# A change to a kernel

A Trainium2 kernel in raw Bass. Each change is traced through the code before it is run; then its result is given, and at the end why.

## The inputs

From the reference program:

~~~python
kernel_name = 'mk_gps_d1_gnn_r8_e12f5e'
~~~

The reference program's inputs, by name, type and shape:

~~~text
x: float32 [1250, 512]
src: int32 [41250]
dst: int32 [41250]
L0_gnn_W_self: float32 [512, 512]
L0_gnn_W_neigh: float32 [512, 512]
L0_gnn_b: float32 [512]
L0_mix_W_qkv: float32 [1536, 512]
L0_mix_b_qkv: float32 [1536]
L0_mix_W_out: float32 [512, 512]
L0_mix_b_out: float32 [512]
L0_ffn_router_w1: float32 [128, 512]
L0_ffn_router_b1: float32 [128]
L0_ffn_router_w2: float32 [8, 128]
L0_ffn_router_b2: float32 [8]
L0_ffn_norm_s_w: float32 [512]
L0_ffn_norm_s_b: float32 [512]
L0_ffn_norm_t_w: float32 [512]
L0_ffn_norm_t_b: float32 [512]
L0_ffn_sp_in_w: float32 [4, 1536, 512]
L0_ffn_sp_in_b: float32 [4, 1536]
L0_ffn_sp_out_w: float32 [4, 512, 512]
L0_ffn_sp_out_b: float32 [4, 512]
L0_ffn_tq_w: float32 [4, 512, 512]
L0_ffn_tq_b: float32 [4, 512]
L0_ffn_tk_w: float32 [4, 512, 512]
L0_ffn_tk_b: float32 [4, 512]
L0_ffn_tv_w: float32 [4, 512, 512]
L0_ffn_tv_b: float32 [4, 512]
L0_ffn_tp_w: float32 [4, 512, 512]
L0_ffn_tp_b: float32 [4, 512]
L0_ffn_cross_in_w: float32 [1536, 512]
L0_ffn_cross_in_b: float32 [1536]
L0_ffn_cross_out_w: float32 [512, 512]
L0_ffn_cross_out_b: float32 [512]
L0_ffn_norm_mlp_w: float32 [512]
L0_ffn_norm_mlp_b: float32 [512]
L0_ffn_mlp_w1: float32 [2048, 512]
L0_ffn_mlp_b1: float32 [2048]
L0_ffn_mlp_w2: float32 [512, 2048]
L0_ffn_mlp_b2: float32 [512]
~~~

## The kernel

This version passes the check below. Parts that the changes do not touch are left out, as marked.

~~~python
import numpy as np
from contextlib import ExitStack
import concourse.bass as bass
from concourse import mybir
F32 = mybir.dt.float32
F32R = mybir.dt.float32r
F16 = mybir.dt.float16
BF16 = mybir.dt.bfloat16
I32 = mybir.dt.int32
ACT = mybir.ActivationFunctionType
ALU = mybir.AluOpType
AX = mybir.AxisListType
NODES, D, HEADS, EXPERTS = 1250, 512, 8, 4
HD = D // HEADS
SCALE = HD ** -0.5
TOK = 125
NT = NODES // TOK
FB = D // 128
NP = 418
TP = 3 * NP
# ... lines 21 to 23 left out
NCH = EDGES // (ET * CH)
EPC = ET * CH
WIN = 32
NW = 40
# ... lines 28 to 31 left out
EPS = 1e-5
MLPQ = 4
BLK = FB * 128
V_GNN, V_MIX, V_MIXO = 0, 4, 16
V_SW, V_SB, V_TW, V_TB = 20, 24, 28, 32
V_CIN, V_COUT, V_MW, V_MB, V_M1, V_M2, V_R1 = 36, 48, 52, 56, 60, 76, 80
NVEC = 81
PASSES = 12
MLP_ORDER = [("up", 0), ("up", 1), ("down", 0), ("up", 2), ("down", 1), ("up", 3), ("down", 2), ("down", 3)]
MLP_BLOCKS = [(kind, i, r) for kind, i in MLP_ORDER for r in range(4)]
# ... lines 42 to 48 stand in the diff
GROUPS = [(0, 500), (500, 500), (1000, 250)]
# ... lines 50 to 53 left out
def side_order():
    keys = lambda i: [("k", i, p) for p in range(3)]
    turns = lambda i: [("kt", i, b) for b in range(3)]
    rows = lambda kind, *ts: [(kind, t) for t in ts]
# ... lines 58 to 86 left out
SIDE_PLAN, SIDE_AT = side_plan()
# ... lines 88 to 92 left out
SUM_IN = {t: SIDE_AT["g", t, 2] + 1 for t in range(NT - 1)}
ROW_IN = {t: max(SUM_IN[t] + 1, SIDE_AT["r", t] + 3) for t in range(NT - 1)}
# ... lines 95 to 109 left out
    t0, nt = TB[b]
    return max(STEP_NO[n, i, h, x] for i in range(5) for x in range(blocks_in(n, i)) if t0 <= 2 * x + 1 and 2 * x < t0 + nt)
def first_use(n, h, b):
    t0, nt = TB[b]
# ... lines 114 to 161 left out
        before = order[:order.index(task)][-1:]
# ... lines 163 to 212 left out
SIDE, AT = plan_steps()
# ... lines 214 to 243 left out
ORDER = block_order()
NO = {name: k for k, name in enumerate(ORDER)}
W_MLP = len(ORDER)
def load_order():
    at = {name: g for g, name in WEIGHTS_AT}
    events = []
    for k, name in enumerate(ORDER):
        if k < NO["k", 0]:
            continue
        before = ORDER[k - 3]
        if name[0] in "kqv" and name[1] == 8 or name == ("out_t", 3):
            g = FIRST[8, 0] - 1
# ... lines 256 to 262 stand in the diff
    steps = []
# ... lines 264 to 278 left out
    held, banks, before, slot = {}, {}, {}, 0
# ... lines 280 to 297 left out
        before[entry] = list(dict.fromkeys(held[b] for b in use if b in held))
# ... lines 299 to 304 left out
def build(nc, A, out):
    ctx = ExitStack()
    with ctx:
        def sem(name):
            return ctx.enter_context(nc.semaphore(name))
        place = {"end": -(-nc.sbuf_base // 64) * 64}
        def sb(name, shape, dt, pos=None):
            pos = place["end"] if pos is None else pos
            size = 2 if dt in (F16, BF16) else 4
            for s in shape[1:]:
                size *= s
            place["end"] = pos + -(-size // 64) * 64
            assert place["end"] <= nc.sbuf_usable_end, name
            return nc.alloc_sbuf_tensor_at(name, shape, dt, offset=pos)
        ident = sb("ident", [128, 128], F32)
# ... lines 320 to 323 left out
        vecs = sb("vecs", [128, NVEC], F32)
        sp_vecs = sb("sp_vecs", [128, 16], F32)
        tp_vecs = sb("tp_vecs", [128, 16], F32)
        small = sb("small", [128, 8], F32)
# ... lines 328 to 333 left out
        xa_hi = sb("xa_hi", [128, FB, TP], F32R)
        xa_lo = sb("xa_lo", [128, FB, TP], F32R)
        xb_at = place["end"]
        xb_hi = sb("xb_hi", [128, FB, TP], F32R)
        xb_lo = sb("xb_lo", [128, FB, TP], F32R)
        feat_at = place["end"]
        feat = sb("feat", [128, FB, TP], F32)
# ... lines 341 to 343 left out
        tok_a = sb("tok_a", [TOK, NT, D], F32, work_at)
# ... lines 345 to 356 left out
        context = sb("context", [128, FB, 128], F32)
# ... lines 358 to 364 stand in the diff
        q_rows = sb("q_rows", [128, FB, D], F32, adj2_at)
# ... lines 366 to 368 left out
        set_hi = sb("set_hi", [128, FB, D], F32R, xb_at)
        set_lo = sb("set_lo", [128, FB, D], F32R)
        kept_at = place["end"]
        kept = sb("kept", [TOK, NT, D], F32)
# ... lines 373 to 396 left out
        win_no = sb("win_no", [128, NW], F32)
        chunk_i = sb("chunk_i", [128, 1], I32)
        chunk_f = sb("chunk_f", [128, 4], F32)
        inside = sb("inside", [NCH, 3, NW], F32)
        bounds_c = sb("bounds_c", [NW, 2], F32)
# ... lines 402 to 408 stand in the diff
        mean_col = sb("mean_col", [TOK, 1], F32)
# ... lines 410 to 420 left out
        o_plane = sb("o_plane", [128, 2, TP], F32R)
        share = sb("share", [64, 2, 2 * TOK], F32)
        max_part = sb("max_part", [TOK, QR, 2, 2, 5], F32)
        max_col = sb("max_col", [TOK, QR, 2, 33], F32)
# ... lines 425 to 430 stand in the diff
        wq_lo = sb("wq_lo", [128, FB, D], F32R)
        fold_out = sb("fold_out", [128, 2, D], F32)
        assert place["end"] <= feat_at
        oc_hi = sb("oc_hi", [128, FB, TP], F32R, xa_at)
        oc_lo = sb("oc_lo", [128, FB, TP], F32R)
# ... lines 436 to 459 left out
        ps = ctx.enter_context(nc.psum_tensor("ps", [128, 8, 512], F32))
        d_x1 = nc.dram_tensor("d_x1", [TOK, NT, D], F32, kind="Internal").ap()
        d_xn = nc.dram_tensor("d_xn", [TOK, NT, D], F32, kind="Internal").ap()
# ... lines 463 to 467 left out
        s_ld_x = [sem(f"s_ld_x{x}") for x in range(3)]
# ... lines 469 to 474 left out
        s_tr = sem("s_tr")
        s_tr_act = sem("s_tr_act")
        s_tr_dve = sem("s_tr_dve")
        s_ln = sem("s_ln")
        s_ln_sqrt = sem("s_ln_sqrt")
        s_ln_done = sem("s_ln_done")
        s_tmp = sem("s_tmp")
# ... lines 482 to 502 left out
        s_agg = sem("s_agg")
        s_degree = sem("s_degree")
# ... lines 505 to 510 stand in the diff
        s_xt_ld = sem("s_xt_ld")
        s_pool_mm = sem("s_pool_mm")
        s_route = sem("s_route")
# ... lines 514 to 576 left out
        s_acc = sem("s_acc")
# ... lines 578 to 584 stand in the diff
        def sum_bank(t):
            return 6 if t < 4 else 2 + 2 * (t % 3)
        def plane_of(n):
            if n < 4:
                return xb_hi[:, n, :], xb_lo[:, n, :]
# ... lines 590 to 599 left out
        def _(sp):
# ... lines 601 to 623 left out
            for t in range(NT):
# ... lines 625 to 637 stand in the diff
            expert_vec = lambda name, e: A[name][bass.ds(e, 1), :, :].rearrange("o p n -> (o p) n")
# ... lines 639 to 649 left out
            for what, *at in LOADS:
                if what == "w" and at[0] == "q" and at[1] >= 8:
                    k, x = NO["q", at[1]], at[1] - 8
# ... lines 653 to 655 left out
                    sp.dma_start(w_raw[:, k % 3, :].rearrange("p (c n) -> p c n", c=FB),
# ... lines 657 to 665 stand in the diff
                    sp.wait_ge(s_fold_act, at[0] + 1)
                    sp.dma_start(d_fold[at[0]], fold_out[:, at[0] % 2, :]).then_inc(s_fold_st[at[0] % 2], 16)
                if what == "xt":
                    sp.wait_ge(s_q, 20)
                    sp.wait_ge(s_xt_st, 32)
# ... lines 671 to 677 stand in the diff
                if n < 3:
# ... lines 679 to 682 left out
# ... lines 683 to 689 stand in the diff
# ... lines 690 to 706 left out
        def _(pool):
# ... lines 708 to 767 left out
            pool.tensor_tensor(row_mix[32:33, :], sum_row[32:33, :], f32(row_mix[32:33, :]), ALU.subtract).then_inc(s_row_mix, 1)
            for t in range(NT):
# ... lines 770 to 776 stand in the diff
                k = NO["fold", j]
                if j == 0:
                    pool.wait_ge(s_xt_st, 32)
                hi, lo = (wo_hi, wo_lo) if j < FB else (wq_hi, wq_lo)
# ... lines 781 to 785 left out
            def split_plane(n, p):
# ... lines 787 to 795 left out
                cols = slice(NP * p, NP * p + NP)
                hi, lo = plane_of(n)
                done = 6 * (n if n < 8 else n - 1) + 2 * p
# ... lines 799 to 808 stand in the diff
# ... lines 809 to 816 left out
# ... lines 817 to 822 stand in the diff
                    if what == "plane":
                        split_plane(*at)
                    elif at[0] == "fold":
# ... lines 826 to 864 left out
            for n in range(3, 8):
                split_mlp(n)
                for t in (2 * n - 6, 2 * n - 5):
# ... lines 868 to 870 left out
                    pool.tensor_tensor(tok_x[:, t, :], tok_x[:, t, :], x1_back[:, t % 4, :], ALU.add).then_inc(s_base, 1)
# ... lines 872 to 874 left out
        def _(act):
            wide = lambda b: ps[:, b:b + 3, 0:NP]
            flat = lambda ap: ap.rearrange("p (a n) -> p a n", a=3)
# ... lines 878 to 901 stand in the diff
                act.wait_ge(s_side, SIDE_NO[task])
                if what == "k":
                    i, p = at
                    cols = min(NP, NODES - NP * p)
                    act.wait_ge(s_ld_vec, 16)
                    ins = act.activation(mix_k[:, i % 2, NP * p:NP * p + cols], ps[:, bank, 0:cols], ACT.Identity,
                                         bias=vecs[:, V_MIX + i:V_MIX + i + 1])
                if what == "v":
                    ins = act.activation(mix_v[:, at[0], :], ps[0:TOK, bank, :], ACT.Copy)
                if what == "kt":
                    t0, nt = TB[at[1]]
# ... lines 913 to 941 left out
            for w in range(NW):
# ... lines 943 to 953 left out
                if w in KEY_MAX:
                    i = KEY_MAX[w]
                    act.wait_ge(s_kmax, i + 1)
# ... lines 957 to 969 stand in the diff
                col, bank = b0 + n % 4, BANKS["K", n, p][0]
                cols = slice(NP * p, NP * p + NP)
# ... lines 972 to 977 left out
            def key_copy(n, p):
                cols = slice(NP * p, NP * p + NP)
# ... lines 980 to 1014 left out
            def row_in(n, i):
                bank = BANKS["R", n, i][0]
                act.wait_ge(s_max_row, 5 * n + i + 1)
                for h, r in ((0, 64), (1, 0)):
                    ins = act.activation(q_row[h][r:r + 1, ring(n, i), :], ps[32 * h:32 * h + 1, bank, 0:2 * TOK], ACT.Copy, scale=-1.0)
                ins.then_inc(s_max_in, 1)
# ... lines 1021 to 1054 left out
            def second_out(task):
                what, *at = task
                if what == "K":
                    key_copy(*at)
# ... lines 1059 to 1066 stand in the diff
                    act.wait_ge(s_score, FIRST[8, 0])
                    for p in range(3):
                        cols = slice(NP * p, NP * p + NP)
                        act.activation(plane_of(7)[0][:, cols], feat[:, 3, cols], ACT.Copy).then_inc(s_last_hi, 1)
                    for j in range(FB - 1):
                        act.wait_ge(s_pj_add, j + 1)
                        act.activation(xa_hi[:, j, :], feat[:, j, :], ACT.Copy).then_inc(s_pj_a, 1)
                    for p in range(3):
                        cols = slice(NP * p, NP * p + NP)
                        act.wait_ge(s_pj_add, FB + p)
                        act.activation(xa_hi[:, 3, cols], feat[:, 3, cols], ACT.Copy).then_inc(s_pj_a, 1)
# ... lines 1078 to 1094 left out
                    value_hi(n, h, b)
# ... lines 1096 to 1101 stand in the diff
                    for task in SIDE[g]:
# ... lines 1103 to 1107 left out
            for p in range(3):
                act.activation(oc_hi[:, 3, NP * p:NP * p + NP], feat[:, 3, NP * p:NP * p + NP], ACT.Copy).then_inc(s_oc_hi, 1)
            def root(b):
                t0, nt = TB[b]
                act.wait_ge(s_end, 8 * b + 3)
                act.activation(end_r[:, 1, t0:t0 + nt], end_r[:, 0, t0:t0 + nt], ACT.Sqrt).then_inc(s_end_sqrt, 1)
# ... lines 1114 to 1129 left out
            for q in range(4 * MLPQ):
# ... lines 1131 to 1133 left out
                act.activation(flat(mlp_tmp[:, q % 2, :]), wide(3 * (q % 2)), ACT.Gelu,
                               bias=vecs[:, V_M1 + q:V_M1 + q + 1]).then_inc(s_gelu, 1)
        @block.vector
        def _(dve):
# ... lines 1138 to 1141 left out
            dve.memset(small[:, :], 0.0).then_inc(s_constv, 1)
            dve.wait_ge(s_const, 2)
            dve.tensor_copy(identb[:, :], ident[:, :]).then_inc(s_constv, 1)
            dve.wait_ge(s_const, 4)
            for half in range(2):
# ... lines 1147 to 1166 stand in the diff
                dve.tensor_tensor(h, q, q, ALU.mult).then_inc(s_ln, 1)
                dve.wait_ge(s_ln, 8 * n + 5)
                dve.tensor_tensor(h, h, v, ALU.mult).then_inc(s_ln, 1)
                dve.wait_ge(s_ln, 8 * n + 6)
                dve.tensor_scalar(h, h, -0.5, 1.5, ALU.mult, ALU.add).then_inc(s_ln, 1)
# ... lines 1172 to 1204 stand in the diff
                ins.then_inc(s_edge, 1)
# ... lines 1206 to 1247 left out
            dve.tensor_copy(small[:, 7:8], small[:, 5:6]).then_inc(s_hot_free, RING)
# ... lines 1249 to 1252 left out
            dve.wait_ge(s_row, 3)
# ... lines 1254 to 1261 stand in the diff
            def chunk_rows(w, p):
                n = dve.snap(count, min_val=0, max_val=NCH * NW)
                dve.wait_ge(s_hot_free, n + 1)
                for c in range(CH):
                    row = onehot[:, bass.ds((n % RING) * CH + c, 1), :].rearrange("p o n -> p (o n)")
                    low = low_t[:, bass.ds(p, 1), c:c + 1].rearrange("p o c -> p (o c)")
                    key = key_t[:, bass.ds(p, 1), c:c + 1].rearrange("p o c -> p (o c)")
# ... lines 1269 to 1277 left out
            def sum_in(t):
                bank = sum_bank(t)
                dve.wait_ge(s_agg, t + 1)
                dve.tensor_scalar(degree[:, t:t + 1], ps[0:TOK, bank, D // 2:D // 2 + 1], 1.0, None, ALU.max).then_inc(s_degree, 1)
                dve.wait_ge(s_degree, 2 * t + 1)
                dve.reciprocal(inv_deg[:, t:t + 1], degree[:, t:t + 1]).then_inc(s_degree, 1)
                dve.wait_ge(s_degree, 2 * t + 2)
                dve.wait_ge(s_side_out, SIDE_NO["s", t])
                here = near[:, t, :].rearrange("p (h n) -> p h n", h=2)
                dve.scalar_tensor_tensor(here, ps[0:TOK, bank:bank + 2, 0:D // 2], inv_deg[:, t:t + 1], here, ALU.mult, ALU.add)\
                    .then_inc(s_sum_in, 1)
            def row_in(t):
                dve.wait_ge(s_sum_in, t + 1)
                dve.wait_ge(s_kept, t + 1)
                dve.scalar_tensor_tensor(kept[:, t, :], near[:, t, :], 0.0, kept[:, t, :], ALU.max, ALU.add).then_inc(s_x1, 1)
                dve.wait_ge(s_x1, t + 1)
                return dve.bn_stats(ln_stats[:, t, :], kept[:, t, :])
            for w in range(NW):
                lo = dve.value_load(bounds_i[0:1, w:w + 1], min_val=0, max_val=NCH - 3)
                hi = dve.value_load(bounds_i[0:1, w + NW:w + NW + 1], min_val=3, max_val=NCH)
                if w in KEY_MAX:
                    i = KEY_MAX[w]
                    dve.wait_ge(s_side_out, SIDE_NO["k", i, 2])
                    dve.tensor_reduce(key_st[:, i, 0:1], mix_k[:, i % 2, 0:NODES], AX.X, ALU.max, negate=True).then_inc(s_kmax, 1)
# ... lines 1302 to 1308 left out
                for t in range(NT - 1):
                    if SUM_IN[t] == w:
                        sum_in(t)
                    if ROW_IN[t] == w:
# ... lines 1313 to 1363 stand in the diff
            dve.tensor_tensor(bo_parts[:, :, 1], sp_vecs[:, 12:16], f32(bo_parts[:, :, 0]), ALU.subtract).then_inc(s_bo, 1)
            HALF = [slice(0, 64), slice(64, 128)]
            def key_lo(n, p):
                bias, b0 = BIAS[n // 4]
                col, bank = b0 + n % 4, BANKS["K", n, p][0]
                cols = slice(NP * p, NP * p + NP)
# ... lines 1370 to 1387 left out
                dve.tensor_reduce(cq_bias[:, 0:FB], ps[:, BANKS["F", FB][0], 0:2 * FB].rearrange("p (j x) -> p j x", x=2),
                                  AX.X, ALU.add).then_inc(s_fold_bias, 1)
# ... lines 1390 to 1546 left out
            for kind, i in MLP_ORDER:
                if kind == "up":
                    for r in range(4):
# ... lines 1550 to 1557 left out
                        for t in (2 * q - 4, 2 * q - 3):
                            if 0 <= t < NT:
                                dve.wait_ge(s_ld_down, 16)
                                dve.wait_ge(s_base, t + 1)
                                dve.tensor_tensor(tok_x[:, t, :], tok_x[:, t, :], bias_down[:, :], ALU.add).then_inc(s_based, 1)
                else:
                    for t in range(NT):
# ... lines 1565 to 1567 left out
                        dve.tensor_tensor(tok_x[:, t, :], ps[0:TOK, 6 + t % 2, :], tok_x[:, t, :], ALU.add)\
# ... lines 1569 to 1586 stand in the diff
                    neighbours(*at)
# ... lines 1588 to 1660 left out
                if what == "s":
# ... lines 1662 to 1668 stand in the diff
                    pe.wait_ge(s_side_out, SIDE_NO["y", NT - 1] if t < 4 else len(SIDE_NO))
                    before = [x for x in range(t) if sum_bank(x) == bank]
                    if before:
                        pe.wait_ge(s_sum_in, before[-1] + 1)
                cols = slice(TOK * t - GROUPS[t // 4][0], TOK * t - GROUPS[t // 4][0] + TOK)
                for x in ((0, 1, 2, 3), (4, 5, 6), (7, 8, 9))[part]:
# ... lines 1675 to 1682 stand in the diff
                for c in range(CH):
                    ins = pe.transpose(ps[0:ET, x, c * NCH:(c + 1) * NCH], src[:, c * ET:(c + 1) * ET], ident[0:NCH, 0:NCH])
                ins.then_inc(s_edge_tr, 1)
            pe.wait_ge(s_edge, EDGE_INSIDE)
            for x in range(2):
                ins = pe.transpose(ps[0:NW, 2, 128 * x:128 * x + NCH], inside[:, x, :], ident[0:NCH, 0:NCH])
            ins.then_inc(s_edge_tr, 1)
            pe.wait_ge(s_edge, EDGE_BOUNDS)
            for x in range(2):
# ... lines 1692 to 1698 stand in the diff
            pe.reg_mov(count, 0)
            def chunk_counts(bank, first, last):
                n = pe.snap(count, min_val=0, max_val=NCH * NW)
# ... lines 1702 to 1710 left out
            for w in range(NW):
                lo = pe.value_load(bounds_i[0:1, w:w + 1], min_val=0, max_val=NCH - 3)
                hi = pe.value_load(bounds_i[0:1, w + NW:w + NW + 1], min_val=3, max_val=NCH)
# ... lines 1714 to 1719 left out
                with pe.Fori(lo + 1, hi - 1):
                    chunk_counts(w % 2, False, False)
                for task in SIDE_PLAN[w][2]:
# ... lines 1723 to 1744 stand in the diff
# ... lines 1745 to 1766 left out
            def linear(role, n, x_hi, x_lo, bank, first, width):
                pe.wait_ge(s_w_split, NO[role, n] + 1)
                for c in range(FB):
                    for y, (w, x) in enumerate(((w_hi, x_hi), (w_hi, x_lo), (w_lo, x_hi))):
# ... lines 1771 to 1773 left out
# ... lines 1774 to 1780 stand in the diff
                    pe.wait_ge(s_pj_lo, 4 + p)
                linear("k", n, xa_hi, xa_lo, BANKS["K", n, p][0], NP * p, NP).then_inc(s_k, 1)
            def queries(n, i):
                left(("Q", n, i))
                if n == 8 and i == 0:
                    pe.wait_ge(s_plane, 24)
                hi, lo = (xb_hi, xb_lo) if n >= 8 else (xa_hi, xa_lo)
                linear("q", n, hi, lo, BANKS["Q", n, i][0], 2 * TOK * i, 2 * TOK).then_inc(s_q, 1)
            def value_linear(n, p):
                left(("V", n, p))
                linear("v", n, xa_hi, xa_lo, BANKS["V", n, p][0], NP * p, NP).then_inc(s_v, 1)
# ... lines 1792 to 2007 left out
    rows = lambda w: np.ascontiguousarray(w).reshape(-1, 128, D)
# ... lines 2009 to 2044 left out
~~~

## The check

Each version is built for the chip and then run in the instruction-level simulator with its race detector on. The run must end, and the outputs must be finite and agree with the reference within bounds. A version can fail by a data race, a semaphore race, a deadlock, NaN or inf, wrong values, a read of memory that it has not written, or a refusal by the build. The simulator fills memory that was never written with NaN and refuses most reads of bytes that still belong to an earlier tile.

## Change 1, to the kernel above

~~~diff
--- before.py
+++ after.py
@@ -42,7 +42,7 @@
 def block_no(kind, i, r):
     return MLP_BLOCKS.index((kind, i, r))
 RING = 4
-ROUTE_STEPS = 10
+ROUTE_STEPS = 11
 EDGE_KEYS, EDGE_INSIDE, EDGE_BOUNDS, EDGE_DONE = 9, 21, 25, 28
 ROW = 64
 TB = [(0, 4), (4, 4), (8, 2)]
@@ -256,7 +256,7 @@
         else:
             g = max(at.get(before, -1), FIRST[8, 0] if k > NO["v", 8] else -1)
         events.append((g, k, ("w", *name)))
-    events += [(AT["F", x], 0, ("fold", x)) for x in range(FB)] + [(AT["Q", 3, 4], 0, ("xt",)), (0, 0, ("store",))]
+    events += [(AT["F", x], 0, ("fold", x)) for x in range(FB)] + [(AT["Q", 3, 4], 0, ("xt",)), (28, 0, ("store",)), (-1, NO["v", 0] + 0.5, ("rows",))]
     return [event[2] for event in sorted(events)]
 LOADS = load_order()
 def tensor_steps():
@@ -358,7 +358,7 @@
         row_gnn = sb("row_gnn", [128, D], F32R)
         ln_stats = sb("ln_stats", [TOK, NT, 6], F32)
         ln_mv = sb("ln_mv", [TOK, NT, 2], F32)
-        ln_r = sb("ln_r", [TOK, 4, NT], F32)
+        ln_r = sb("ln_r", [TOK, 4, 2, NT], F32)
         mix_v = sb("mix_v", [TOK, NT, D], F32, adj1_at)
         assert place["end"] <= adj1_at + 20480
         mix_k = sb("mix_k", [128, 2, NODES], F32, adj2_at)
@@ -402,7 +402,9 @@
         bounds_r = sb("bounds_r", [1, 2, NW], F32)
         assert place["end"] <= near_at + 4 * NT * (D - 128)
         tok_b = sb("tok_b", [TOK, NT, D], F32, tok_b_at)
-        norm_tmp = sb("norm_tmp", [128, 2, 4 * TOK], F32)
+        set_rows = sb("set_rows", [TOK, NT, D], F32)
+        norm_tmp = sb("norm_tmp", [128, 2, 4 * TOK], F32, feat_at)
+        pool_row = sb("pool_row", [1, D], F32)
         router_w1 = sb("router_w1", [128, FB, 128], F32)
         router_w2 = sb("router_w2", [128, 2 * EXPERTS], F32)
         router_b2 = sb("router_b2", [1, 2 * EXPERTS], F32)
@@ -425,6 +427,8 @@
         bo_parts = sb("bo_parts", [128, FB, 2], F32R)
         cq_bias = sb("cq_bias", [128, 2 * FB], F32)
         mask_turned = sb("mask_turned", [128, 3 * TOK], BF16)
+        xb_tmp = sb("xb_tmp", [128, 2, NODES // 2], F32)
+        z_feat = sb("z_feat", [128, FB, TP], F32, xb_at)
         wo_hi = sb("wo_hi", [128, FB, D], F32R, xb_at)
         wo_lo = sb("wo_lo", [128, FB, D], F32R)
         wq_hi = sb("wq_hi", [128, FB, D], F32R)
@@ -505,6 +509,12 @@
         s_sum_in = sem("s_sum_in")
         s_x1 = sem("s_x1")
         s_st = sem("s_st")
+        s_set_hi = sem("s_set_hi")
+        s_xb_pad = sem("s_xb_pad")
+        s_xb_lo = sem("s_xb_lo")
+        s_xb_hi = sem("s_xb_hi")
+        s_xb_tmp = sem("s_xb_tmp")
+        s_tok = sem("s_tok")
         s_st_xn = sem("s_st_xn")
         s_xn_back = sem("s_xn_back")
         s_xt_st = sem("s_xt_st")
@@ -578,7 +588,9 @@
         s_out = sem("s_out")
         f32 = lambda ap: ap.bitcast(F32)
         TR2 = 12
-        TRD = {0: 0, TR2: 12}
+        TR_BANK = (6, 7, 4, 1)
+        FIRST_ROWS = NT - 1
+        XB_AT = {3 + 3 * x: x for x in range(2 * FB)}
         BIAS = [(sp_vecs, 0), (tp_vecs, 0), (vecs, V_CIN)]
         def side_bank(task):
             return SIDE_BANK + SIDE_NO[task] % SIDE_BANKS
@@ -625,13 +637,16 @@
                 if t >= 2:
                     sp.wait_ge(s_kept, t - 1)
                 sp.dma_start(x_part[:, t % 2, :], x_dram[:, t, :]).then_inc(s_ld_xp[t % 2], 16)
-            sp.wait_ge(s_x1, NT)
+            sp.wait_ge(s_x1, 8)
             sp.dma_start(router_w1[:, :, :], A["router_w1"]).then_inc(s_ld_router, 16)
             sp.dma_start(router_w2[:, :], A["router_w2"]).then_inc(s_ld_router, 16)
             sp.dma_start(router_b2[:, :], A["router_b2"]).then_inc(s_ld_router, 16)
-            sp.dma_start(d_x1, kept[:, :, :]).then_inc(s_st, 16)
-            sp.wait_ge(s_ln_done, 2 * NT)
-            sp.dma_start(d_xn, tok_b[:, :, :]).then_inc(s_st_xn, 16)
+            for x in range(4):
+                sp.dma_start(d_x1[:, 2 * x:2 * x + 2, :], kept[:, 2 * x:2 * x + 2, :]).then_inc(s_st, 16)
+            sp.wait_ge(s_tok, 8)
+            sp.dma_start(d_xn[:, 0:8, :], tok_b[:, 0:8, :]).then_inc(s_st_xn, 16)
+            sp.wait_ge(s_x1, NT)
+            sp.dma_start(d_x1[:, 8:NT, :], kept[:, 8:NT, :]).then_inc(s_st, 16)
             sp.wait_ge(s_route, ROUTE_STEPS)
             e_sp = sp.value_load(route_i[0:1, 0:1], min_val=0, max_val=EXPERTS - 1)
             e_tp = sp.value_load(route_i[0:1, 1:2], min_val=0, max_val=EXPERTS - 1)
@@ -657,9 +672,14 @@
                                  d_fold[:, :, 128 * x:128 * x + 128].rearrange("c p n -> p c n")).then_inc(s_w_raw[k % 3], 16)
                 elif what == "w":
                     weights(NO[at[0], at[1]], block_for(*at))
+                if what == "rows":
+                    sp.wait_ge(s_tok, FIRST_ROWS)
+                    sp.wait_ge(s_ln_done, 2 * NT - 1)
+                    sp.dma_start(d_xn[:, 8:NT, :], tok_b[:, 8:NT, :]).then_inc(s_st_xn, 16)
                 if what == "store":
-                    sp.wait_ge(s_tr_act, 24)
-                    sp.wait_ge(s_tmp, 24)
+                    sp.wait_ge(s_xb_pad, 2)
+                    sp.wait_ge(s_xb_hi, 2 * FB)
+                    sp.wait_ge(s_xb_lo, 2 * FB)
                     sp.dma_start(d_xt[0], f32(xb_hi[:, :, :])).then_inc(s_xt_st, 16)
                     sp.dma_start(d_xt[1], f32(xb_lo[:, :, :])).then_inc(s_xt_st, 16)
                 if what == "fold":
@@ -671,7 +691,7 @@
                     sp.dma_start(f32(xa_hi[:, :, :]), d_xt[0]).then_inc(s_xt_ld, 16)
                     sp.dma_start(f32(xa_lo[:, :, :]), d_xt[1]).then_inc(s_xt_ld, 16)
             sp.wait_ge(s_q, 60)
-            sp.wait_ge(s_st_xn, 16)
+            sp.wait_ge(s_st_xn, 32)
             sp.dma_start(tok_z[:, :, :], d_xn).then_inc(s_xn_back, 16)
             sp.dma_start(bias_out[:, :], A["bias_out"]).then_inc(s_ld_bias, 16)
             def mlp_weights(n):
@@ -683,7 +703,7 @@
             for n in range(3):
                 mlp_weights(n)
             sp.wait_ge(s_oc_lo, 3)
-            sp.wait_ge(s_st, 16)
+            sp.wait_ge(s_st, 80)
             sp.dma_start(bias_down[:, :], A["bias_down"]).then_inc(s_ld_down, 16)
             for x in range(2):
                 sp.dma_start(x1_back[:, 2 * x:2 * x + 2, :], d_x1[:, 2 * x:2 * x + 2, :]).then_inc(s_x1_back[x], 16)
@@ -770,7 +790,7 @@
                 pool.wait_ge(s_side_out, SIDE_NO["r", t])
                 pool.wait_ge(s_ld_xp[t % 2], 16 * (t // 2 + 1))
                 pool.tensor_tensor(kept[:, t, :], kept[:, t, :], x_part[:, t % 2, :], ALU.add).then_inc(s_kept, 1)
-            pool.wait_ge(s_x1, NT)
+            pool.wait_ge(s_x1, 8)
             pool.memset(mean_col[:, :], 1.0 / NODES).then_inc(s_const, 1)
             pool.iota(expert_no_i[:, :], [[0, 2], [1, EXPERTS]], base=-100, channel_multiplier=0).then_inc(s_const, 1)
             def split_fold(j):
@@ -799,10 +819,22 @@
                 pool.tensor_copy(hi[:, cols], feat[:, n % 4, cols]).then_inc(s_plane, 1)
                 pool.wait_ge(s_plane, done + 1)
                 pool.tensor_tensor(lo[:, cols], feat[:, n % 4, cols], f32(hi[:, cols]), ALU.subtract).then_inc(s_plane, 1)
+            pool.wait_ge(s_ln, 16)
+            for t in range(FIRST_ROWS):
+                pool.tensor_scalar(tok_b[:, t, :], kept[:, t, :], ln_mv[:, t, 0:1], ln_r[:, 1, 0, t:t + 1], ALU.subtract, ALU.mult)\
+                    .then_inc(s_tok, 1)
+            def temporal_low(x):
+                f, cols = x // 2, slice(NODES // 2 * (x % 2), NODES // 2 * (x % 2 + 1))
+                if x == 0:
+                    pool.wait_ge(s_st, 80)
+                    pool.memset(f32(xb_hi[:, :, NODES:TP]), 0.0).then_inc(s_xb_pad, 1)
+                    pool.memset(f32(xb_lo[:, :, NODES:TP]), 0.0).then_inc(s_xb_pad, 1)
+                pool.wait_ge(s_xb_hi, x + 1)
+                pool.tensor_tensor(xb_lo[:, f, cols], xb_tmp[:, x % 2, :], f32(xb_hi[:, f, cols]), ALU.subtract).then_inc(s_xb_lo, 1)
             for role in "kqv":
                 split_next(role, 0)
-            pool.wait_ge(s_st_xn, 16)
-            pool.wait_ge(s_tmp, 24)
+            pool.wait_ge(s_st_xn, 32)
+            pool.wait_ge(s_tmp, 12)
             pool.wait_ge(s_w_split, NO["v", 0] + 1)
             pool.memset(f32(k_rest[0][64:128, :, :]), 1.0).then_inc(s_clear, 1)
             pool.wait_ge(s_clear, 1)
@@ -817,6 +849,8 @@
             pool.affine_select(out=mask_turned[:, :], in_=mask_turned[:, :], compare_op=ALU.is_ge, fill=NEG, base=-TOK,
                                pattern=[[1, 3 * TOK]], channel_multiplier=-1).then_inc(s_turned, 1)
             for g in range(len(STEP)):
+                if g in XB_AT:
+                    temporal_low(XB_AT[g])
                 if POOL_AT[g]:
                     pool.wait_ge(s_score, g + 1)
                 for what, *at in POOL_AT[g]:
@@ -878,24 +912,27 @@
             act.wait_ge(s_constv, 2)
             def ln_root(n):
                 act.wait_ge(s_ln, 8 * n + 3)
-                act.activation(ln_r[:, 1, :], ln_r[:, 0, :], ACT.Sqrt).then_inc(s_ln_sqrt, 1)
-            def banks_to_feature(base, targets):
-                m = base
+                rows = (slice(0, NT), slice(0, FIRST_ROWS), slice(FIRST_ROWS, NT))[n]
+                act.activation(ln_r[:, 1, :, rows], ln_r[:, 0, :, rows], ACT.Sqrt).then_inc(s_ln_sqrt, 1)
+            def features_in():
+                m = 0
                 for t0, nt in TB:
                     for f in range(FB):
                         act.wait_ge(s_tr, m + 1)
-                        for x, (dst, sc, bi) in enumerate(targets):
-                            o = dst[:, f, t0 * TOK:(t0 + nt) * TOK]
-                            src = ps[:, 6 + m % 2, 0:nt * TOK]
-                            if sc is None:
-                                ins = act.activation(o, src, ACT.Copy)
-                            else:
-                                ins = act.activation(o, src, ACT.Identity, scale=vecs[:, sc + f:sc + f + 1],
-                                                     bias=vecs[:, bi + f:bi + f + 1])
-                        ins.then_inc(s_tr_act, 1)
+                        act.activation(xa_hi[:, f, t0 * TOK:(t0 + nt) * TOK], ps[:, 6 + m % 2, 0:nt * TOK], ACT.Copy).then_inc(s_tr_act, 1)
                         m += 1
+            def set_in(m):
+                (t0, nt), f = TB[m // FB], m % FB
+                span, src = slice(t0 * TOK, (t0 + nt) * TOK), ps[:, TR_BANK[m % 4], 0:nt * TOK]
+                act.wait_ge(s_tr, TR2 + m + 1)
+                act.activation(xa_hi[:, f, span], src, ACT.Identity, scale=vecs[:, V_SW + f:V_SW + f + 1],
+                               bias=vecs[:, V_SB + f:V_SB + f + 1]).then_inc(s_set_hi, 1)
+                if f == FB - 1:
+                    act.wait_ge(s_st, 16)
+                    act.wait_ge(s_tok, 2)
+                act.activation(z_feat[:, f, span], src, ACT.Copy).then_inc(s_tr_act, 1)
             ln_root(0)
-            banks_to_feature(0, [(xa_hi, None, None)])
+            features_in()
             def side_out(task):
                 what, *at = task
                 bank = side_bank(task)
@@ -957,13 +994,28 @@
                     act.activation(mix_k[:, i % 2, 0:NODES], mix_k[:, i % 2, 0:NODES], ACT.Exp, bias=key_st[:, i, 0:1],
                                    accum_out=key_st[:, i, 1:2]).then_inc(s_kexp, 1)
             ln_root(1)
+            for m in range(6):
+                set_in(m)
             ln_root(2)
-            act.wait_ge(s_pool_mm, 2)
+            act.activation(small[:, 6:7], small[:, 5:6], ACT.Gelu)
+            set_in(6)
+            act.wait_ge(s_pool_mm, 3)
             act.activation(small[:, 4:5], ps[:, 5, 8:9], ACT.Gelu, bias=vecs[:, V_R1:V_R1 + 1]).then_inc(s_route_act, 1)
-            act.wait_ge(s_route, 3)
+            act.activation(small[:, 6:7], small[:, 5:6], ACT.Exp)
+            set_in(7)
+            act.wait_ge(s_route, 4)
             act.activation(route[:, 16:24], route[:, 0:8], ACT.Exp, bias=route[:, 8:9], accum_out=route[:, 9:10])\
                 .then_inc(s_route_act, 1)
-            banks_to_feature(TR2, [(xa_hi, V_SW, V_SB), (xb_hi, V_TW, V_TB)])
+            for m in range(8, 12):
+                set_in(m)
+            def temporal_set(x):
+                f, cols = x // 2, slice(NODES // 2 * (x % 2), NODES // 2 * (x % 2 + 1))
+                if x >= 2:
+                    act.wait_ge(s_xb_lo, x - 1)
+                act.activation(xb_tmp[:, x % 2, :], z_feat[:, f, cols], ACT.Identity, scale=vecs[:, V_TW + f:V_TW + f + 1],
+                               bias=vecs[:, V_TB + f:V_TB + f + 1]).then_inc(s_xb_tmp, 1)
+                act.wait_ge(s_xb_tmp, x + 1)
+                act.activation(xb_hi[:, f, cols], xb_tmp[:, x % 2, :], ACT.Copy).then_inc(s_xb_hi, 1)
             HALF = [slice(0, 64), slice(64, 128)]
             def key_hi(n, p):
                 bias, b0 = BIAS[n // 4]
@@ -1059,8 +1111,9 @@
                 if what == "Q":
                     query_copy(*at)
             act.wait_ge(s_ld_ev, 32)
-            act.wait_ge(s_st_xn, 16)
-            act.wait_ge(s_tmp, 24)
+            act.wait_ge(s_st_xn, 32)
+            act.wait_ge(s_tmp, 12)
+            act.wait_ge(s_tr_act, 24)
             for first, end in ((0, FIRST[8, 0]), (FIRST[8, 0], len(STEP))):
                 if first:
                     act.wait_ge(s_o, 80)
@@ -1096,6 +1149,8 @@
                 for g in range(first, end):
                     if g + LEAD < end:
                         exponent(g + LEAD)
+                    if g in XB_AT:
+                        temporal_set(XB_AT[g])
                     if g > first:
                         for task in SIDE[g - 1]:
                             second_out(task)
@@ -1147,20 +1202,16 @@
                 s, o = slice(ROW * half, ROW * half + ROW), slice(ROW * (1 - half), ROW * (1 - half) + ROW)
                 dve.tensor_copy(identb_half[s, :], ident[o, :]).then_inc(s_constv, 1)
                 dve.tensor_copy(mask_half[s, :], causal_mask[o, :]).then_inc(s_constv, 1)
-            def norm(n, src, dst):
-                if n != 1:
-                    for t in range(NT):
-                        if n == 0 and t in (0, 4, 8):
-                            dve.wait_ge(s_ld_x[t // 4], 16)
-                        ins = dve.bn_stats(ln_stats[:, t, :], src[:, t, :])
-                    ins.then_inc(s_ln, 1)
+            def spread_of(n, rows):
                 dve.wait_ge(s_ln, 8 * n + 1)
-                for t in range(NT):
+                for t in range(NT)[rows]:
                     ins = dve.bn_aggr(ln_mv[:, t, :], ln_stats[:, t, :])
                 ins.then_inc(s_ln, 1)
                 dve.wait_ge(s_ln, 8 * n + 2)
-                v, r, q, h = (ln_r[:, x, :] for x in range(4))
-                dve.tensor_scalar(v, ln_mv[:, :, 1], EPS, None, ALU.add).then_inc(s_ln, 1)
+                dve.tensor_scalar(ln_r[:, 0, 1, rows], ln_mv[:, rows, 1], 1.0 + EPS, EPS * EPS, ALU.mult, ALU.add)
+                dve.tensor_scalar(ln_r[:, 0, 0, rows], ln_mv[:, rows, 1], EPS, None, ALU.add).then_inc(s_ln, 1)
+            def scale_of(n, rows):
+                v, r, q, h = (ln_r[:, x, :, rows] for x in range(4))
                 dve.wait_ge(s_ln_sqrt, n + 1)
                 dve.reciprocal(q, r).then_inc(s_ln, 1)
                 dve.wait_ge(s_ln, 8 * n + 4)
@@ -1172,33 +1223,29 @@
                 dve.wait_ge(s_ln, 8 * n + 7)
                 dve.tensor_tensor(r, q, h, ALU.mult).then_inc(s_ln, 1)
                 dve.wait_ge(s_ln, 8 * n + 8)
-                for t in range(NT):
-                    dve.tensor_scalar(dst[:, t, :], src[:, t, :], ln_mv[:, t, 0:1], ln_r[:, 1, t:t + 1],
-                                      ALU.subtract, ALU.mult).then_inc(s_ln_done, 1)
-            def banks_to_feature(base, targets):
-                m = base
+            def normed(dst, src, t, twice):
+                dve.tensor_scalar(dst[:, t, :], src[:, t, :], ln_mv[:, t, 0:1], ln_r[:, 1, twice, t:t + 1], ALU.subtract, ALU.mult)\
+                    .then_inc(s_ln_done, 1)
+            def features_lo():
+                m = 0
                 for t0, nt in TB:
                     for f in range(FB):
+                        span = slice(t0 * TOK, (t0 + nt) * TOK)
                         dve.wait_ge(s_tr_act, m + 1)
-                        span = slice(t0 * TOK, (t0 + nt) * TOK)
-                        src = ps[:, 6 + m % 2, 0:nt * TOK]
-                        if targets[0][2] is None:
-                            hi, lo = targets[0][:2]
-                            dve.tensor_tensor(lo[:, f, span], src, f32(hi[:, f, span]), ALU.subtract).then_inc(s_tr_dve, 1)
-                        else:
-                            written = len(targets) * (m - base)
-                            if written:
-                                dve.wait_ge(s_tmp, written)
-                            for x, (hi, lo, sc, bi) in enumerate(targets):
-                                ins = dve.tensor_scalar(norm_tmp[:, x, 0:nt * TOK], src, vecs[:, sc + f:sc + f + 1],
-                                                        vecs[:, bi + f:bi + f + 1], ALU.mult, ALU.add)
-                            ins.then_inc(s_tr_dve, 1)
-                            dve.wait_ge(s_tr_dve, m + 1)
-                            for x, (hi, lo, sc, bi) in enumerate(targets):
-                                ins = dve.tensor_tensor(lo[:, f, span], norm_tmp[:, x, 0:nt * TOK], f32(hi[:, f, span]),
-                                                        ALU.subtract)
-                                ins.then_inc(s_tmp, 1)
+                        dve.tensor_tensor(xa_lo[:, f, span], ps[:, 6 + m % 2, 0:nt * TOK], f32(xa_hi[:, f, span]), ALU.subtract)\
+                            .then_inc(s_tr_dve, 1)
                         m += 1
+            def set_lo_in(m):
+                (t0, nt), f = TB[m // FB], m % FB
+                span, tmp = slice(t0 * TOK, (t0 + nt) * TOK), norm_tmp[:, m % 2, 0:nt * TOK]
+                dve.wait_ge(s_tr, TR2 + m + 1)
+                if m >= 2:
+                    dve.wait_ge(s_tmp, m - 1)
+                dve.tensor_scalar(tmp, ps[:, TR_BANK[m % 4], 0:nt * TOK], vecs[:, V_SW + f:V_SW + f + 1],
+                                  vecs[:, V_SB + f:V_SB + f + 1], ALU.mult, ALU.add).then_inc(s_tr_dve, 1)
+                dve.wait_ge(s_tr_dve, TR2 + m + 1)
+                dve.wait_ge(s_set_hi, m + 1)
+                dve.tensor_tensor(xa_lo[:, f, span], tmp, f32(xa_hi[:, f, span]), ALU.subtract).then_inc(s_tmp, 1)
             done = [0]
             def step(ins):
                 done[0] += 1
@@ -1254,8 +1301,16 @@
             for p, row, x in ((32, row_mix, 0), (96, row_mix, 0), (32, row_gnn, 1)):
                 dve.tensor_tensor(row[p:p + 1, :], raw_rows[p:p + 1, x, :], f32(row[p:p + 1, :]), ALU.subtract).then_inc(s_row, 1)
             dve.tensor_copy(ones_r[:, :], raw_ones[:, :]).then_inc(s_row, 1)
-            norm(0, tok_a, tok_a)
-            banks_to_feature(0, [(xa_hi, xa_lo, None, None)])
+            for t in range(NT):
+                if t in (0, 4, 8):
+                    dve.wait_ge(s_ld_x[t // 4], 16)
+                ins = dve.bn_stats(ln_stats[:, t, :], tok_a[:, t, :])
+            ins.then_inc(s_ln, 1)
+            spread_of(0, slice(0, NT))
+            scale_of(0, slice(0, NT))
+            for t in range(NT):
+                normed(tok_a, tok_a, t, 0)
+            features_lo()
             dve.memset(near_rows[:, :, :, D // 2:D // 2 + 1], 1.0).then_inc(s_one_col, 1)
             count = dve.alloc_register("hot_count")
             dve.reg_mov(count, 0)
@@ -1313,51 +1368,65 @@
                         row_in(t)
                 with dve.Fori(lo, hi) as p:
                     chunk_rows(w, p)
-            for t in range(NT):
-                if t == NT - 1 or SUM_IN[t] >= NW:
+            for t in range(NT - 1):
+                if SUM_IN[t] >= NW:
                     sum_in(t)
-            for t in range(NT):
-                if t == NT - 1 or ROW_IN[t] >= NW:
+                if ROW_IN[t] >= NW:
                     ins = row_in(t)
+            assert max(ROW_IN, key=ROW_IN.get) == NT - 2 and ROW_IN[NT - 2] >= NW > ROW_IN[NT - 3]
             ins.then_inc(s_ln, 1)
-            dve.wait_ge(s_x1, NT)
+            early, late = slice(0, FIRST_ROWS), slice(FIRST_ROWS, NT)
+            spread_of(1, early)
             dve.memset(f32(xa_hi[:, :, NODES:TP]), 0.0)
             dve.memset(f32(xa_lo[:, :, NODES:TP]), 0.0)
-            norm(1, kept, tok_b)
-            dve.wait_ge(s_ln_done, 2 * NT)
-            norm(2, tok_b, tok_a)
-            dve.wait_ge(s_st, 16)
-            dve.memset(f32(xb_hi[:, :, NODES:TP]), 0.0)
-            dve.memset(f32(xb_lo[:, :, NODES:TP]), 0.0)
-            dve.memset(feat[:, :, NODES:TP], 0.0)
+            scale_of(1, early)
+            for t in range(8):
+                normed(set_rows, kept, t, 1)
+            for m in range(4):
+                set_lo_in(m)
+            sum_in(NT - 1)
+            row_in(NT - 1).then_inc(s_ln, 1)
+            spread_of(2, late)
+            set_lo_in(4)
+            scale_of(2, late)
+            normed(tok_b, kept, 9, 0)
+            normed(set_rows, kept, 8, 1)
+            normed(set_rows, kept, 9, 1)
+            set_lo_in(5)
             dve.wait_ge(s_pool_mm, 1)
+            dve.tensor_copy(pool_row[:, :], ps[0:1, 5, :]).then_inc(s_route, 1)
+            dve.wait_ge(s_pool_mm, 2)
             dve.tensor_copy(pooled[:, :], ps[:, 5, 0:FB]).then_inc(s_route, 1)
-            dve.wait_ge(s_pool_mm, 3)
+            set_lo_in(6)
+            dve.wait_ge(s_pool_mm, 4)
             dve.wait_ge(s_ld_router, 48)
             dve.tensor_tensor(route[:, 0:8], ps[0:1, 5, 16:24], router_b2[:, :], ALU.add).then_inc(s_route, 1)
-            dve.wait_ge(s_route, 2)
+            dve.wait_ge(s_route, 3)
             dve.tensor_reduce(route[:, 8:9], route[:, 0:8], AX.X, ALU.max, negate=True).then_inc(s_route, 1)
+            set_lo_in(7)
             dve.wait_ge(s_route_act, 2)
             dve.reciprocal(route[:, 10:11], route[:, 9:10]).then_inc(s_route, 1)
-            dve.wait_ge(s_route, 4)
+            dve.wait_ge(s_route, 5)
             dve.tensor_scalar(route[:, 24:32], route[:, 16:24], route[:, 10:11], None, ALU.mult).then_inc(s_route, 1)
-            dve.wait_ge(s_route, 5)
+            dve.wait_ge(s_route, 6)
             dve.tensor_reduce(route[:, 32:34], route[:, 24:32].rearrange("o (a n) -> o a n", a=2), AX.X, ALU.max)\
                 .then_inc(s_route, 1)
-            dve.wait_ge(s_route, 6)
+            dve.wait_ge(s_route, 7)
             dve.wait_ge(s_const, 11)
             for h in range(2):
                 ins = dve.tensor_scalar(route[:, 40 + 4 * h:44 + 4 * h], route[:, 24 + 4 * h:28 + 4 * h],
                                         route[:, 32 + h:33 + h], None, ALU.is_ge)
             dve.tensor_copy(expert_no[:, :], expert_no_i[:, :]).then_inc(s_route, 1)
-            dve.wait_ge(s_route, 7)
+            dve.wait_ge(s_route, 8)
             dve.tensor_tensor(route[:, 48:56], route[:, 40:48], expert_no[:, :], ALU.mult).then_inc(s_route, 1)
-            dve.wait_ge(s_route, 8)
+            dve.wait_ge(s_route, 9)
             dve.tensor_reduce(route[:, 56:58], route[:, 48:56].rearrange("o (a n) -> o a n", a=2), AX.X, ALU.min)\
                 .then_inc(s_route, 1)
-            dve.wait_ge(s_route, 9)
+            dve.wait_ge(s_route, 10)
             dve.tensor_scalar(route_i[:, :], route[:, 56:58], 100.0, None, ALU.add).then_inc(s_route, 1)
-            banks_to_feature(TR2, [(xa_hi, xa_lo, V_SW, V_SB), (xb_hi, xb_lo, V_TW, V_TB)])
+            for m in range(8, 12):
+                set_lo_in(m)
+            dve.memset(feat[:, :, NODES:TP], 0.0)
             dve.wait_ge(s_ld_ev, 32)
             dve.tensor_copy(bo_parts[:, :, 0], sp_vecs[:, 12:16]).then_inc(s_bo, 1)
             dve.wait_ge(s_bo, 1)
@@ -1569,18 +1638,30 @@
                             .then_inc(s_acc, 1)
         @block.tensor
         def _(pe):
-            def to_feature(base, norm_no, src):
-                m = base
+            def to_feature():
+                m = 0
                 for t0, nt in TB:
-                    pe.wait_ge(s_ln_done, NT * norm_no + t0 + nt)
+                    pe.wait_ge(s_ln_done, t0 + nt)
                     for f in range(FB):
-                        if m - base >= 2:
-                            pe.wait_ge(s_tr_dve, TRD[base] + (m - base) - 1)
+                        if m >= 2:
+                            pe.wait_ge(s_tr_dve, m - 1)
                         for t in range(nt):
                             ins = pe.transpose(ps[:, 6 + m % 2, t * TOK:(t + 1) * TOK],
-                                               src[:, t0 + t, 128 * f:128 * f + 128], ident[0:TOK, 0:TOK])
+                                               tok_a[:, t0 + t, 128 * f:128 * f + 128], ident[0:TOK, 0:TOK])
                         ins.then_inc(s_tr, 1)
                         m += 1
+            def set_turn(m):
+                (t0, nt), f = TB[m // FB], m % FB
+                pe.wait_ge(s_ln_done, NT + (4, 8, 11)[m // FB])
+                if m < 4:
+                    pe.wait_ge(s_sum_in, (9, 9, 8, 9)[m])
+                else:
+                    pe.wait_ge(s_tr_dve, TR2 + m - 3)
+                    pe.wait_ge(s_tr_act, TR2 + m - 3)
+                for t in range(nt):
+                    ins = pe.transpose(ps[:, TR_BANK[m % 4], t * TOK:(t + 1) * TOK], set_rows[:, t0 + t, 128 * f:128 * f + 128],
+                                       ident[0:TOK, 0:TOK])
+                ins.then_inc(s_tr, 1)
             def side(task):
                 what, *at = task
                 if what == "g":
@@ -1662,7 +1743,7 @@
                     pe.wait_ge(s_w_split, NO["gs", FB - 1] + 1)
                     ins = rows_by(at[0], set_hi, set_lo, row_gnn)
                 ins.then_inc(s_side, 1)
-            def neighbours(t, part):
+            def neighbours(t, part, turns=()):
                 bank = sum_bank(t)
                 if part == 0:
                     pe.wait_ge(s_win_free, 2 + rows_known(t))
@@ -1675,8 +1756,10 @@
                     for h in range(2):
                         ins = pe.matmul(ps[0:TOK, bank + h, 0:257 - h], adj[t // 4][:, x, cols], near_rows[:, x, h, 0:257 - h],
                                         start=(x == 0), stop=(x == NT - 1))
-                if part == 2:
-                    ins.then_inc(s_agg, 1)
+                    if x == NT - 1:
+                        ins.then_inc(s_agg, 1)
+                    if x in turns:
+                        set_turn(turns.index(x))
             pe.wait_ge(s_constv, 2)
             pe.wait_ge(s_edge, EDGE_KEYS)
             for x, src in enumerate((src_low, edge_key)):
@@ -1692,7 +1775,7 @@
                 ins = pe.transpose(ps[0:1, 3, 64 * x:64 * x + NW], bounds_c[:, x:x + 1], ident[0:NW, 0:NW])
             ins.then_inc(s_edge_tr, 1)
             pe.wait_ge(s_edge, EDGE_DONE)
-            to_feature(0, 0, tok_a)
+            to_feature()
             for task in SIDE_BEFORE:
                 side(task)
             count = pe.alloc_register("hot_used")
@@ -1723,22 +1806,31 @@
                     side(task)
                 chunk_counts(w % 2, False, True)
             for part in range(3):
-                neighbours(NT - 1, part)
-            pe.wait_ge(s_ln_done, 2 * NT)
+                neighbours(NT - 1, part, (2, 3, 4, 5, 6, 7, 8, 9))
             pe.wait_ge(s_const, 11)
+            pe.wait_ge(s_sum_in, 8)
+            for t in range(NT):
+                if t < FIRST_ROWS:
+                    pe.wait_ge(s_tok, t + 1)
+                else:
+                    pe.wait_ge(s_ln_done, 2 * NT - 1)
+                ins = pe.matmul(ps[0:1, 5, :], mean_col[:, :], tok_b[:, t, :], start=(t == 0), stop=(t == NT - 1))
+            ins.then_inc(s_pool_mm, 1)
+            set_turn(8)
+            pe.wait_ge(s_route, 1)
             for f in range(FB):
-                for t in range(NT):
-                    ins = pe.matmul(ps[:, 5, f:f + 1], tok_b[:, t, 128 * f:128 * f + 128], mean_col[:, :],
-                                    start=(t == 0), stop=(t == NT - 1))
+                ins = pe.matmul(ps[:, 5, f:f + 1], pool_row[:, 128 * f:128 * f + 128], ident[0:1, 0:1], start=True, stop=True)
             ins.then_inc(s_pool_mm, 1)
-            pe.wait_ge(s_route, 1)
+            pe.wait_ge(s_route, 2)
             pe.wait_ge(s_ld_router, 48)
             for f in range(FB):
                 ins = pe.matmul(ps[:, 5, 8:9], router_w1[:, f, :], pooled[:, f:f + 1], start=(f == 0), stop=(f == FB - 1))
             ins.then_inc(s_pool_mm, 1)
+            set_turn(9)
             pe.wait_ge(s_route_act, 1)
             pe.matmul(ps[0:1, 5, 16:24], small[:, 4:5], router_w2[:, :], start=True, stop=True).then_inc(s_pool_mm, 1)
-            to_feature(TR2, 2, tok_a)
+            set_turn(10)
+            set_turn(11)
             def left(banks_of):
                 for entry in BEFORE[banks_of]:
                     what, *at = entry
@@ -1774,7 +1866,8 @@
             def keys(n, p):
                 left(("K", n, p))
                 if n == 0 and p == 0:
-                    pe.wait_ge(s_tmp, 24)
+                    pe.wait_ge(s_tmp, 12)
+                    pe.wait_ge(s_tr_act, 24)
                 if n == 4 and p == 0:
                     pe.wait_ge(s_xt_ld, 32)
                 if n == 8:
~~~

### Trace

1. Hunks in order.
- Constants: `ROUTE_STEPS` 10→11. `load_order` moves "store" to step 28 and adds "rows".
- Allocation: `ln_r` becomes [TOK,4,2,NT]; `set_rows`, `pool_row`, `xb_tmp` and `z_feat` (at `xb_at`) are new; `norm_tmp` moves to `feat_at`.
- Semaphores and tables: six semaphores; `TR_BANK`=(6,7,4,1), `FIRST_ROWS`=9, `XB_AT`.
- SP: `d_x1` goes out in five stores on `s_st`, `d_xn` in two on `s_st_xn`; new waits for "rows" and "store".
- Pool: waits for `s_x1` 8, writes rows 0..8 of `tok_b`, adds `temporal_low`.
- ACT: row ranges in `ln_root`, new `features_in`, `set_in`, `temporal_set`, and table warm-ups into `small[:,6:7]`.
- DVE: `norm` is split into `spread_of`, `scale_of`, `normed`; new `set_lo_in`; routing is renumbered.
- PE: `set_turn` is interleaved into `neighbours(NT-1)`; pooling goes through `pool_row` in bank 5; `keys` has new waits.

2. Does `s_ln` still count by 8? For n=0, the last `bn_stats` gives 1, `bn_aggr` 2, and the second tensor_scalar 3. The scale steps give 4, 5, 6, 7, 8. For n=1, `ins.then_inc(s_ln, 1)` from `row_in(8)` gives 9, ending at 16. `row_in(NT - 1).then_inc(s_ln, 1)` gives 17, ending at 24. ACT waits for 3, 11, 19, and Pool's `wait_ge(s_ln, 16)` matches the early scales. The counts close.

3. Is the double normalisation right? After the first, the variance is v/(v+e). The combined factor is 1/sqrt((v+e)(v/(v+e)+e)) = 1/sqrt(v(1+e)+e²). The line `1.0 + EPS, EPS * EPS, ALU.mult, ALU.add` produces that. The mean is unchanged. The values are right.

4. `s_ln_done`: 10 from n=0, 18 after eight `set_rows`, 19 after `tok_b` row 9, 21 after `set_rows` 8 and 9. `set_turn` waits for 14, 18, 21. "rows" waits for 19 and `s_tok` 9, which are exactly the producers of rows 8 and 9.

5. Can PE, ACT and DVE lock up? At x=2 PE runs turn 0, at x=5 turn 3, at x=6 turn 4, at x=9 turn 7. Turn 4 needs `s_tr_dve` 13 and `s_tr_act` 13, both from block 0. Turn 7 needs 16. DVE runs low parts 0..3 before `sum_in(9)`, which needs `s_agg` 10. That increment comes at x=9, before turn 7, and turns 0..6 need at most 15. ACT runs `set_in(5)` before `ln_root(2)`; turn 5 needs 14 and is already possible. Turn 8 needs `s_ln_done` 21 and 17 of each reader; DVE reaches these before waiting for `s_pool_mm` 2. No cycle appears.

6. Bank reuse. Rows 8 used banks 6 and 7, and `s_sum_in` 9 frees them; row 7 used 4 and 5, freed by 8. `neighbours(9)` holds banks 2 and 3 while the turns use 6, 7, 4, 1, so no open accumulation group shares a bank with a transpose. Bank 1's window readers are in omitted lines; the wait `2 + rows_known(t)` precedes the turn, though its value is not printed.

7. Two readers of one bank. ACT has `act.wait_ge(s_tr, TR2 + m + 1)` and reads the bank twice. DVE has `dve.wait_ge(s_tr, TR2 + m + 1)` and then reads `ps[:, TR_BANK[m % 4], ...]`. The old DVE code first waited for `s_tr_act`. Now `s_set_hi` is awaited only after DVE's PSUM read. At m=0 both engines may read bank 6, all quadrants, together. The Trainium skill's PSUM page counts ScalarE read against VectorE read of one bank and quadrant as a collision, which is a chip hazard. The bytes are only read, so an ordinary overlap detector need not complain. This stays open as a possible B.

8. Routing count: `pool_row` 1, `pooled` 2, logits 3, negated max 4, reciprocal 5, scaling 6, maxima 7, `expert_no` 8, product 9, min 10, `route_i` 11. `ROUTE_STEPS` 11 agrees. `s_pool_mm` is 1 for the mean row, 2 for the turned row, 3 for the first layer, 4 for logits. The mean row is one [1,512] fp32 bank, and bank 5 is freed by `s_sum_in` 8. DVE's copy moves it to SBUF before PE reads it. This is legal.

9. `z_feat` starts at `xb_at` and takes 4*1254*4 = 20064 bytes. `set_hi` and `set_lo` take 8192 each, so `kept` starts at offset 16384. Block f=3 of `z_feat` runs from 15048 to 20064. It overlaps all of `kept` row 0 (16384..18432) and the first 1632 bytes of row 1. So ACT's write at m=3 must follow every reader of those rows. DVE's normed reads are ordered through `s_ln_done` and `s_tr`. Pool's reads are covered by `act.wait_ge(s_tok, 2)`. The store of rows 0 and 1 to `d_x1` is meant to be covered by `act.wait_ge(s_st, 16)`.

10. Does 16 on `s_st` mean that first store? SP issues, with no wait between them, `for x in range(4): sp.dma_start(d_x1[:, 2 * x:2 * x + 2, :], ...).then_inc(s_st, 16)`. Four transfers are in flight on one semaphore. The DMA page states that completion is not FIFO per issuing engine and that a wait can be filled by another DMA's early engine increments. Eight increments of store 0 with eight of store 1 give 16 while store 0 still reads `kept`. ACT's wait can therefore be met by different increments, and its write into row 0's bytes is then unordered with the DMA's read. Could another wait order it? Before `set_in(3)`, ACT waits only on `s_ln`, `s_tr`, `s_tok`, its other compute counts and `s_ld_vec`, which a load raises. None comes from the completion of a store. The other printed shared counters are awaited at their full sum: `s_ld_router` 48, `s_st_xn` 32, `s_xt_st` 32, `s_xt_ld` 32, `s_ld_ev` 32. In-flight slots such as `s_ld_xp[t % 2]` and `s_x1_back[x]` have one semaphore each. The partial wait is a fault.

11. Temporal pass: `xb_hi` and `z_feat` share bytes. `temporal_set` reads `z_feat` into `xb_tmp`, waits for `s_xb_tmp` x+1, then overwrites only the same columns. Slot x%2 is reused after `s_xb_lo` x-1. `temporal_low` waits for `s_st` 80, the full sum, before `xb_lo` covers `kept`. The last x is 7, at step 24; "store" is at 28. These close.

12. `pool_row` lies at `feat_at`+4032..6080 and overlaps the feat padding at 5000; the memset of feat comes after `s_pool_mm` 2, so PE has read it. The router tiles now follow into the feat region and load at `s_x1` 8, while windows still run; what lives there is in omitted lines and is not judged.

13. Ranking: the `s_st` wait at 16 is a structural semaphore fault on every schedule, since four unordered transfers raise that count. The concurrent reads of bank 6 come earlier but depend on read pairs being counted. Deadlock and wrong counts closed. The forecast is a semaphore race at `act.wait_ge(s_st, 16)`.

Verdict before the run: it fails with a semaphore race (chance of passing: 20 in 100).

### Result

The version failed with a data race.

~~~text
PsumBankConflict: PSUM bank conflict (core 0): Activation READ(ps) and the earlier DVE READ(ps) both use PSUM bank 6, partitions 0-31, and nothing orders them: the earlier instruction is DVE instruction #1084 and engine Activation is only synchronized with DVE instructions through #1079.
Prior Instruction I-9273 : DVE TensorScalarPtr wait:S[s_tr]>=13 out=[dt.float32@norm_tmp_123_set:[[1000, 128], [1, 500]]] in=[dt.float32@ps_set+3072:[[4096, 128], [1, 500]], dt.float32@vecs_54_set+20:[[81, 128], [1, 1]], dt.float32@vecs_54_set+24:[[81, 128], [1, 1]]] op0=AluOpType.mult reverse0=False op1=AluOpType.add reverse1=False apply_transpose=False is_tensor_scalar_addr=False is_scalar_tensor_tensor=False is_tensor_tensor_scan=False negate_second_output=False  update:S[s_tr_dve]++1
Current Instruction I-1848 : ACT Activation wait:S[s_tr]>=13 out=[dt.float32r@xa_hi_62_set:[[5016, 128], [1, 500]]] in=[dt.float32@ps_set+3072:[[4096, 128], [1, 500]], dt.float32@vecs_54_set+24:[[81, 128], [1, 1]], dt.float32@vecs_54_set+20:[[81, 128], [1, 1]], 0] func=ActivationFunctionType.Identity  update:S[s_set_hi]++1
~~~

## Trying a fix

Step 7 found this: ACT `set_in(0)` and DVE `set_lo_in(0)` both wait for `s_tr` 13, then read bank 6. DVE must wait for `s_tr_act` TR2+m+1, after both ACT reads. Step 10's partial `s_st` wait also needs 64, all four stores.

~~~diff
--- before.py
+++ after.py
@@ -929,5 +929,5 @@
                                bias=vecs[:, V_SB + f:V_SB + f + 1]).then_inc(s_set_hi, 1)
                 if f == FB - 1:
-                    act.wait_ge(s_st, 16)
+                    act.wait_ge(s_st, 64)
                     act.wait_ge(s_tok, 2)
                 act.activation(z_feat[:, f, span], src, ACT.Copy).then_inc(s_tr_act, 1)
@@ -1239,5 +1239,5 @@
                 (t0, nt), f = TB[m // FB], m % FB
                 span, tmp = slice(t0 * TOK, (t0 + nt) * TOK), norm_tmp[:, m % 2, 0:nt * TOK]
-                dve.wait_ge(s_tr, TR2 + m + 1)
+                dve.wait_ge(s_tr_act, TR2 + m + 1)
                 if m >= 2:
                     dve.wait_ge(s_tmp, m - 1)
~~~

DVE now reads each turned bank after both ACT reads, for all twelve blocks. ACT's `set_in(5)` and `set_in(7)` precede its waits on later DVE work, so no cycle appears. DVE's `row_in(9)` follows `s_tr_act` 16, hence the fifth store follows the first wait for `s_st` 64 and the increments it counted. The remaining risk is a hidden overlap of the router tiles or `norm_tmp` with left-out tiles, or a bank still used by a side task. Chance of passing: 77 in 100.

The patched version failed with a data race.

~~~text
RaceCondition: Single-core race (core 0)
WRITE(small_57) without proper synchronization with prior op WRITE(small_57) which is Activation instruction #159, but this WRITE is only synchronized with Activation instructions through #158.
Prior Instruction I-1869 : ACT Activation out=[dt.float32@small_57_set+6:[[8, 128], [1, 1]]] in=[dt.float32@small_57_set+5:[[8, 128], [1, 1]], 0, 1, 0] func=ActivationFunctionType.Gelu 
Current Instruction I-1875 : ACT Activation out=[dt.float32@small_57_set+6:[[8, 128], [1, 1]]] in=[dt.float32@small_57_set+5:[[8, 128], [1, 1]], 0, 1, 0] func=ActivationFunctionType.Exp 
~~~

### A second try, on top of the first

The first fault is gone and another that it hid now shows: the message names no bank, only `small`. Both instructions are the change's warm-ups on ACT. The Gelu, instruction 159, and the later Exp each write `small[:, 6:7]`, and the Gelu carries no increment. Before the Exp, ACT waits for `s_pool_mm` 3. Behind it lie `s_route` 2 and `set_lo_in(5)`, whose wait for `s_tr_act` 18 reaches `set_in(5)`'s last copy; that is very likely number 158. Program order alone does not order the two writes. The repair must supply a completion of ACT later than 159. The real Gelu into `small[:, 4:5]` lies between them and raises `s_route_act` to 1, so a wait for 1 before the Exp orders them without a new count. No second printed pair of this kind is seen.

~~~diff
--- before.py
+++ after.py
@@ -1002,4 +1002,5 @@
             act.wait_ge(s_pool_mm, 3)
             act.activation(small[:, 4:5], ps[:, 5, 8:9], ACT.Gelu, bias=vecs[:, V_R1:V_R1 + 1]).then_inc(s_route_act, 1)
+            act.wait_ge(s_route_act, 1)
             act.activation(small[:, 6:7], small[:, 5:6], ACT.Exp)
             set_in(7)
~~~

The awaited increment comes from an ACT instruction after the first warm-up and before the second, so the writes become ordered. It cannot deadlock, since nothing between depends on the Exp, and the increment to 2 follows the wait. No count or space changes. The remaining risk is a third hidden fault in the later phases: left-out tiles under the router weights, `xb_tmp` or `z_feat`, or the step at which `temporal_set` meets other work. Chance of passing: 69 in 100.

The patched version passed the check.

The run confirms that both waits and the `s_st` bound of 64 pass together; no run tested the 64 alone, and the patched version was not run on a chip. The patch cures both reported faults. It gives up DVE's PSUM read beside ACT's, and `set_lo_in(3)` now also follows ACT's wait for the stores. The wait for `s_set_hi` is now needless and could go. The second try named the wrong instruction as number 158. The Sqrt of `ln_root(2)` stands between `set_in(5)` and the first warm-up, and ACT knows it complete by `s_pool_mm` 3: DVE waits for `s_ln_sqrt` 3 before it writes row 9 of `tok_b`, which PE's pooling awaits. So 158 is most likely that Sqrt. The completion need not be later than 159 either: an increment on 159 itself, waited for before the Exp, would also order the two writes.

## Why change 1 failed

The deciding rule is in the Trainium skill's PSUM page: two engines on one bank and quadrant collide, reads against reads included. Before the change the DVE helper waited for `s_tr_act`, which ACT raised after its last read of the bank. That page measured error 1004 and mostly wrong data for colliding reads, so a run on a chip would raise the error and could read wrong data when the reads overlap.

The second fault has its own rule: the check takes two ScalarE writes to the same bytes as ordered only through a completion that ScalarE has waited for or an explicit drain on ScalarE between them. Before the change neither warm-up existed, and no printed pair of ScalarE instructions wrote `small[:, 6:7]`. No printed line reads that column, so as far as the printed code shows the order of these two writes changes no result, and the wait added for them only meets the check.

The trace in hindsight. Step 7 found the pair and the missing order, then set it aside with "The bytes are only read, so an ordinary overlap detector need not complain". That assumed a detector that looks only for overlapping bytes. Step 13 then ranked a later fault first, although block 0 is met before block 3.

Step 10's fault is real by the DMA page: several stores share `s_st`, and 16 need not mean the first. The failing version stopped before it could be shown, and the patched version waits for 64. The fifth store's increments are harmless to that wait: they come after the first such wait and after the increments that it counted.

Step 1 listed the two warm-ups into `small[:,6:7]`, but no later step checked them against each other.

Step 9 overstated the reach at m=3. Its columns 0 to 499 end at 15048 + 2000 = 17048, so 664 bytes of `kept` row 0 are hit; m=7 and m=11 cover the rest up to 20048, 1616 bytes into row 1.

To carry over. When a change lets ScalarE and VectorE start on one PE semaphore instead of in a chain, check every PSUM bank and quadrant both touch, and count two reads as a conflict. Check scratch outputs too: before ScalarE writes the same bytes again, the check needs it to have waited, directly or through another engine, for the completion of its first write or of a later ScalarE activation, or to have run an explicit drain in between.
